# A change to a kernel

A Trainium2 kernel in raw Bass. Each change is traced through the code before it is run; then its result is given, and at the end why.

## The inputs

From the reference program:

~~~python
kernel_name = 'mk_gnn_preln_d4_gnn_r16_3ef119'
~~~

The reference program's inputs, by name, type and shape:

~~~text
x: float32 [6250, 128]
src: int32 [100000]
dst: int32 [100000]
edge_attr_32: float32 [100000, 32]
edge_attr_32_n2: float32 [100000, 32]
edge_attr_64: float32 [100000, 64]
edge_attr_64_n2: float32 [100000, 64]
edge_type_16: int32 [100000]
edge_weight: float32 [100000]
L0_gnn_eps: float32 [1]
L1_gnn_W_node: float32 [128, 128]
L1_gnn_b_node: float32 [128]
L1_gnn_conv_weight: float32 [3, 128, 128]
L1_gnn_w_ih: float32 [384, 128]
L1_gnn_w_hh: float32 [384, 128]
L1_gnn_b_ih: float32 [384]
L1_gnn_b_hh: float32 [384]
L2_gnn_weight: float32 [8, 128, 128]
L2_gnn_comp: float32 [16, 8]
L2_gnn_attn_w1: float32 [320, 128]
L2_gnn_attn_b1: float32 [128]
L2_gnn_attn_w2: float32 [128, 1]
L2_gnn_attn_b2: float32 [1]
L2_gnn_update: float32 [128, 128]
L3_gnn_W: float32 [128, 128]
L3_gnn_b: float32 [128]
~~~

## The kernel

This version passes the check below. Parts that the changes do not touch are left out, as marked.

~~~python
from contextlib import ExitStack, nullcontext
import concourse.bass as bass
from concourse import mybir
ALU = mybir.AluOpType
ACT = mybir.ActivationFunctionType
AX = mybir.AxisListType
F32 = mybir.dt.float32
BF16 = mybir.dt.bfloat16
I32 = mybir.dt.int32
U32 = mybir.dt.uint32
P = 128
D = 128
N = 6250
E = 100000
GN = 4
NG = -(-N // (P * GN))
NT = NG * GN
NP = NT * P
BLK = -(-N // P)
PAD_NODE = BLK * P - 1
R, B = 16, 8
LAYERS = 3
# ... lines 23 to 25 left out
BANK = 512
LN_EPS = 1e-5
TB = 112
NB = 7
ET = TB * NB
EP = ET * P
FULL = E // P
REST = E - FULL * P
# ... lines 34 to 43 stand in the diff
EW_N = E // EW_P
# ... lines 45 to 51 stand in the diff
C_MAX = (TB * P + (CH - 1) * BLK) // CH
T3_TB, T3_NB = 99, 8
T3 = T3_TB * T3_NB
S3 = T3 + BLK - 1
FULL3 = S3 // RD
ASIDE = T3 * KC
B4 = 4
HALF = NRD // 2
CHUNKS = NB * KC
PASS_L0, PASS_L1, PASS_L2, PASS_L3 = 0, 1, 1 + LAYERS, 2 + LAYERS
PASS_PLACE = PASS_L1
# ... lines 63 to 69 stand in the diff
def tile_at(step):
# ... lines 71 to 77 stand in the diff
        def sb(name, shape, dt=F32):
            return ctx.enter_context(nc.sbuf_tensor(name, shape, dt))
        def sem(name):
            return ctx.enter_context(nc.semaphore(name))
        def dram(name, shape, dt=F32):
            return nc.dram_tensor(name, shape, dt, kind="Internal").ap()
# ... lines 84 to 97 stand in the diff
        ident = sb("ident", [P, P])
        before = sb("before", [P, P])
        before_b = sb("before_b", [P, P], BF16)
# ... lines 101 to 107 stand in the diff
        tcol3 = sb("tcol3", [T3_TB, T3_NB])
        thr3 = sb("thr3", [T3_TB, T3_NB])
        X = sb("X", [P, NT, D])
        HNA = sb("HNA", [P, NT, W1])
        HN = HNA[:, :, 0:D]
        HTA = sb("HTA", [P, NT * W1])
        HT = HTA[:, 0:NP]
        acc3 = HTA[:, :].rearrange("p (t c) -> p t c", c=W1)
        HG = sb("HG", [P, GN, D])
        HS = sb("HS", [P, GN, D])
        gate = sb("gate", [P, T3_NB * SW // 2])
# ... lines 119 to 124 left out
        nbias = sb("nbias", [P, NT])
# ... lines 126 to 151 stand in the diff
        rows0 = 4 * EW_C * DE + EW_N
        rows = HTA[0:TB, rows0:rows0 + 2 * NB * P].rearrange("p (k b c) -> p k b c", k=2, b=NB)
# ... lines 154 to 182 stand in the diff
        pre_w = gate[0:BLK, 3 * BANK:3 * BANK + NB * P].rearrange("s (b c) -> s b c", b=NB)
        hi_f = gate[:, 0:ET]
# ... lines 185 to 190 left out
        rel3 = hs_t
        ix_d = ix_src
        b3_i = w_l[:, :].bitcast(I32)
        key3 = sb("key3", [T3_TB, T3_NB])
# ... lines 195 to 206 left out
        L3_rows = big[:, 0:SC * P].rearrange("p (c x) -> p c x", c=SC)
        bounds_w = big[0:BLK, SC * P:(SC + 2) * P].rearrange("s (k c) -> s k c", k=2)
        bb3 = gate[:, 0:S3]
        of_b3 = gate[0:BLK, S3:2 * S3]
        own3 = gate[:, S3:2 * S3]
        end3 = gate[:, 2 * S3:3 * S3]
# ... lines 213 to 218 stand in the diff
        b_hh = sb("b_hh", [P, 3])
# ... lines 220 to 231 left out
        aw2 = sb("aw2", [R, D])
        ab2 = sb("ab2", [R, 1])
# ... lines 234 to 240 stand in the diff
        s_iota = sem("s_iota")
# ... lines 242 to 247 left out
        s_tabc = sem("s_tabc")
        s_x = [sem(f"s_x{k}") for k in range(XC)]
        s_w = sem("s_w")
        s_rdy = sem("s_rdy")
        s_tr = sem("s_tr")
# ... lines 253 to 258 stand in the diff
        s_ews = sem("s_ews")
        s_qst = sem("s_qst")
        s_qld = [sem("s_qld0"), sem("s_qld1")]
        s_qrdy = sem("s_qrdy")
# ... lines 263 to 265 left out
        s_pl = sem("s_pl")
# ... lines 267 to 274 left out
        s_sct = [sem(f"s_sct{q}") for q in range(4)]
# ... lines 276 to 282 left out
        s_g = [sem(f"s_g{u}") for u in range(RD)]
        s_mm = sem("s_mm")
# ... lines 285 to 290 left out
        s_hst = sem("s_hst")
# ... lines 292 to 304 left out
        s_aw = sem("s_aw")
        s_gs = sem("s_gs")
# ... lines 307 to 322 left out
        def stores(phase):
            return b("hst", phase)
# ... lines 325 to 330 left out
        def rounds(eng, r0, r1):
            return nullcontext(r0) if r1 == r0 + 1 else eng.Fori(r0, r1)
        def group(t, g):
# ... lines 334 to 339 stand in the diff
            for c in range(c0, c1):
                t = i * GN + c // 4
                if t < BLK:
# ... lines 343 to 348 stand in the diff
        def _(sp):
            for s in (s_hst, *s_ts):
                sp.sem_inc(s, 16)
            sp.wait_ge(s_pad, 1)
            for k in range(XC - 1):
                at = slice(k * XT, (k + 1) * XT)
# ... lines 355 to 390 left out
                .then_inc(s_zd, 16)
# ... lines 392 to 402 stand in the diff
                at = bass.ds(c * EW_C, EW_C)
                sp.dma_start(za[:, q, 0, :, :], z_dram[:, at, :]).then_inc(s_ewl[q], 16)
                sp.dma_start(za[:, q, 1, :, :], e_dram[:, at, :]).then_inc(s_ewl[q], 16)
# ... lines 406 to 413 left out
            def h_store(phase, src, ready, at):
                with sp.Fori(0, NG) as i:
                    sp.wait_ge(ready, i + at + 1)
# ... lines 417 to 432 stand in the diff
            t_out = t_rows.rearrange("(t p r) d -> p t (r d)", p=P, r=R)
            def table_out(h):
                def step(i):
                    for t in range(i * GN + 2 * h, min(BLK, i * GN + 2 * h + 2)):
                        for e in range(2):
                            sp.wait_ge(s_te[e], 1 + 2 * (t + 1))
                        sp.dma_start(t_out[:, t, :], t_buf[t % 2]).then_inc(s_ts[t % 2], 16)
                return step
            def rows_out(i):
# ... lines 442 to 447 stand in the diff
                sp.wait_ge(s_a6, b("a6", N3) + i + 1)
                sp.dma_start(out_of[:, bass.ds(i * GN, GN), :], HS[:]).then_inc(s_hst, 16)
            sp.wait_ge(s_a6, b("a6", N3) + NG)
# ... lines 451 to 453 left out
        def _(pool):
# ... lines 455 to 470 left out
            nc.gpsimd.iota(thr3[:], [[KC * T3_TB, T3_NB]], base=KC - 1, channel_multiplier=KC,
# ... lines 472 to 482 stand in the diff
                nc.gpsimd.tensor_tensor(rstd[:, at], var_e[:, at], mhalf[:], ALU.pow).then_inc(s_rs, 1)
                pool.wait_ge(s_rs, b("ln", phase) + i + 1)
                nc.gpsimd.tensor_tensor(nbias[:, at], nmean[:, at], rstd[:, at], ALU.mult).then_inc(s_ln, 1)
            placed = [0]
            def scatter(n):
                for c in range(placed[0], min(CHUNKS, placed[0] + n)):
                    v, k = divmod(c, KC)
                    nc.gpsimd.indirect_dma_start(
                        by_src, bass.IndirectOffsetOnAxis(ap=cix[:, c:c + 1], axis=0),
# ... lines 492 to 506 stand in the diff
                deviation(N0, i)
                if i < SC:
                    gather(E_w[:, i, :], ew_flat.rearrange("(t c) -> t c", c=P), tix[:, i:i + 1]).then_inc(s_tg[1], 16)
# ... lines 510 to 516 stand in the diff
                    pool.wait_ge(s_cix, done)
# ... lines 518 to 524 left out
            for c in range(2):
                gather(erps[:, c * D:(c + 1) * D], h_rows, eix_u[:, c:c + 1]).then_inc(s_eg, 16)
# ... lines 527 to 532 stand in the diff
                pool.wait_ge(s_sct[q], 16 * (CHUNKS // 4))
# ... lines 534 to 545 stand in the diff
            def unit():
                units[0] += 1
                pe.wait_ge(s_rdy, units[0])
# ... lines 549 to 567 stand in the diff
            def staircase(k0, k1, tb, nb, steps):
# ... lines 569 to 578 left out
            def by_step(k, of):
                for c in range(SC):
                    last = nc.tensor.transpose(two[:, k, c * P:(c + 1) * P], of(c), ident[:])
                return last
            def by_edge(k, tiles):
                unit()
                for t in range(NB):
                    at = t * TB if t < 4 else BANK + (t - 4) * TB
                    last = nc.tensor.transpose(two[:, k, at:at + TB], tiles[:, t, :], ident[0:TB, 0:TB])
                last.then_inc(s_tr, 1)
            def turn(dst, src, done):
                for j in range(GN):
                    last = nc.tensor.transpose(ps[:, dst, j * P:(j + 1) * P], src(j), ident[:])
                last.then_inc(done, 1)
            def new_h(j):
                return dS[:, j * P:(j + 1) * P]
# ... lines 595 to 607 stand in the diff
                nc.tensor.transpose(ps[:, 5, l * D:(l + 1) * D], ih_raw[:, l, :], ident[:])
                nc.tensor.transpose(ps[:, 6, l * D:(l + 1) * D], hh_raw[:, l, :], ident[:])
            nc.tensor.transpose(ps[:, 7, 0:D], l3_raw, ident[:]).then_inc(s_tr, 1)
# ... lines 611 to 670 left out
            def ordered_half(k, h, i):
                for rr in range(HALF):
                    one_round(k, h * HALF + rr, D, lambda r, u, rr=rr: order(i, rr, u))
            for l in range(LAYERS):
                pe.wait_ge(s_a10, b("a10", G0 + l))
# ... lines 676 to 686 stand in the diff
                added((k + 1) * S)
# ... lines 688 to 743 left out
            for k in range(2):
                mm(two[:, 2 + k, 0:BANK], bounds_w[:, k, :], of_b3[:, 0:BANK])
                last = mm(two[:, 2 + k, BANK:S3], bounds_w[:, k, :], of_b3[:, BANK:S3])
# ... lines 747 to 753 stand in the diff
                pe.wait_ge(s_a7, b("a7", N2) + i)
                for j in range(GN):
                    last = mm(ps[:, 0, j * D:(j + 1) * D], HT[:, bass.ds((i * GN + j) * P, P)], upd[:])
# ... lines 757 to 774 left out
        def _(dve):
# ... lines 776 to 783 left out
                def turn(self, i, steps):
                    self.k, self.at = 0, i * steps
                def leave(self, turns, steps):
                    assert self.k == steps
                    self.base, self.k, self.at = self.base + turns * steps, 0, 0
# ... lines 789 to 793 left out
            def signal(s):
                V.memset(note[:, noted[0]:noted[0] + 1], 0.0).then_inc(s, 1)
                noted[0] += 1
            units = [0]
            def ready(ins):
                ins.then_inc(s_rdy, 1)
            def unit_done():
                units[0] += 1
                dve.wait_ge(s_tr, units[0])
# ... lines 803 to 814 left out
            V.tensor_scalar(ident[:], irow[:], icol[:], None, ALU.is_equal)
# ... lines 816 to 835 stand in the diff
                for j in range(GN):
# ... lines 837 to 849 left out
            for i in range(NG):
                if i * GN % XT == 0:
                    k = min(i * GN // XT, XC - 1)
# ... lines 853 to 867 stand in the diff
            with dve.Fori(0, NG) as i:
                dve.wait_ge(s_hg, b("ln", LN0) + i + 1)
                V.scalar_tensor_tensor(xg3(i), group(HN, i), eps1[:], xg3(i), ALU.mult, ALU.add).then_inc(s_init, 1)
# ... lines 871 to 882 left out
            def one_round(k, r, ahead, acc, n, of, weight, blocks, extra=None, steps=RD):
                _, at_b = nc.values_load_multi_w_load_instructions(
                    blocks[0:1, bass.ds(r * RD, steps)], engines=[mybir.EngineType.DVE],
                    min_val=0, max_val=BLK - 1,
                    skip_runtime_bounds_check_because="a block of the staircase lies in 0 to BLK - 1 by its construction")
                for u in range(steps):
                    s = r * RD + u
                    if u < ahead:
                        build(k, (u + LEAD) % MR, s + LEAD, of, weight)
                    dve.wait_ge(s_mm, k * S + s + 1)
                    dve.wait_ge(s_add, SLOTS + k * S + s)
                    to = acc[:, bass.ds(at_b[u], 1), 0:n].rearrange("p t d -> p (t d)")
                    V.tensor_tensor(to, to, ps[:, u % SLOTS, 0:n], ALU.add).then_inc(s_add, 1)
# ... lines 896 to 905 stand in the diff
                link(V.tensor_reduce(ew_r[:], za[:, q, 0, :, :], AX.X, ALU.add))
                V.tensor_copy(ew_t[:, bass.ds(c * EW_C, EW_C)], ew_r[:]).then_inc(s_ewc, 1)
# ... lines 908 to 918 left out
            gather_pass(PASS_L0, 0, SORT_AT, X, D, rel, w_l, b_i)
# ... lines 920 to 926 stand in the diff
            link(V.tensor_copy(rows[:, 1], rows_i[:, 1]))
# ... lines 928 to 937 stand in the diff
            V.tensor_copy(ihT, ps[:, 5, 0:3 * D])
# ... lines 939 to 959 left out
            def lanes(t, n, m):
                return t.rearrange("s (b c) -> s b c", c=1).broadcast_to((n, t.shape[1], m))
# ... lines 962 to 973 left out
            V.tensor_copy(pre_w, lanes(c_pre[:], BLK, P))
# ... lines 975 to 986 stand in the diff
            dve.wait_ge(s_tg[1], 16 * SC)
# ... lines 988 to 1005 left out
            def place(r, u):
# ... lines 1007 to 1013 left out
# ... lines 1014 to 1025 stand in the diff
                    V.tensor_copy(pos[:, bass.ds(j * PB, PB)], pos_f[:]).then_inc(s_pos, 1)
            def places(j, q):
                at = bass.ds(j * B4, B4)
# ... lines 1029 to 1032 left out
                def over(t):
                    return t[:, bass.ds(v, 1), :].broadcast_to((P, KC, HB))
# ... lines 1035 to 1048 left out
            for l in range(LAYERS):
# ... lines 1050 to 1067 left out
                else:
                    def order_and_relation(r, u, k=k):
# ... lines 1070 to 1075 stand in the diff
                ph = G0 + l
# ... lines 1077 to 1123 left out
            ready(V.tensor_scalar(adiag[:], ident[0:R, 0:R], alog[:, 1:2], None, ALU.mult))
# ... lines 1125 to 1144 stand in the diff
            V.memset(G[:, :, D:W1], 1.0)
            lead_in(PASS_L2, rel, None)
# ... lines 1147 to 1159 stand in the diff
            unit_done()
# ... lines 1161 to 1163 left out
            link(V.tensor_scalar(own3, own3, icol[:], None, ALU.is_le))
# ... lines 1165 to 1184 stand in the diff
                dve.wait_ge(s_a3, b("a3", N2) + i + 1)
                for j in range(GN):
                    at = bass.ds(i * GN + j, 1)
                    ins = V.scalar_tensor_tensor(tS[:, j * D:(j + 1) * D], ps[:, 0, j * D:(j + 1) * D],
# ... lines 1189 to 1197 left out
            lead_in(PASS_L3, rel3, None)
            dve.wait_ge(s_zero, 1 + NG * (LAYERS + 1))
            with dve.Fori(0, FULL3) as r:
                one_round(PASS_L3, r, RD, acc3, W1, rel3, None, b3_i)
            one_round(PASS_L3, FULL3, 0, acc3, W1, rel3, None, b3_i, steps=S3 - FULL3 * RD)
            dve.wait_ge(s_add, SLOTS + PASS_L3 * S + S3)
            link(V.tensor_scalar(inv_s[:], acc3[:, :, D], 1.0, None, ALU.max))
            link(V.reciprocal(inv_s[:], inv_s[:]))
            def n3_y(i):
                dve.wait_ge(s_a1, b("a1", N3) + i)
                for j in range(GN):
                    at = bass.ds(i * GN + j, 1)
                    ins = V.scalar_tensor_tensor(HG[:, j, :], acc3[:, at, 0:D].rearrange("p t d -> p (t d)"),
# ... lines 1211 to 1213 left out
            def n3_out(i):
# ... lines 1215 to 1217 left out
                for j in range(GN):
                    ins = V.tensor_tensor(HS[:, j, :], ps[:, 0, j * D:(j + 1) * D], b3[:], ALU.add)
# ... lines 1220 to 1223 left out
        def _(act):
# ... lines 1225 to 1236 left out
            act.dma_start(key_i[0:FULL - (NB - 1) * TB, NB - 1:NB],
                         lasts[(NB - 1) * TB:FULL, P - 1:P], allow_slow_non_contiguous=True).then_inc(s_key, 16)
            def tile_table(to, name):
# ... lines 1240 to 1253 stand in the diff
                    if free:
# ... lines 1255 to 1303 left out
            for l in range(LAYERS):
# ... lines 1305 to 1342 left out
                else:
                    unrolled([(0, copy_in(ph)), (4, table_odd(0)), (0, gates_rz), (4, table_odd(1)), (0, gate_n),
# ... lines 1345 to 1355 stand in the diff
                A.copy(HTA[:, lo:hi], zf[:, 0:1].broadcast_to((P, hi - lo))).then_inc(s_zero, 1)
# ... lines 1357 to 1378 left out
~~~

## The check

Each version is built for the chip and then run in the instruction-level simulator with its race detector on. The run must end, and the outputs must be finite and agree with the reference within bounds. A version can fail by a data race, a semaphore race, a deadlock, NaN or inf, wrong values, a read of memory that it has not written, or a refusal by the build. The simulator fills memory that was never written with NaN and refuses most reads of bytes that still belong to an earlier tile.

## Change 1, to the kernel above

~~~diff
--- before.py
+++ after.py
@@ -34,10 +34,14 @@
 S = ET + BLK - 1
 RD = 32
 NRD = S // RD
+RING = 64
+FEED = ET // RD
+ROW_B, ROW_SLOT = 0, 32
+QA = 16
 SC = 7
 SW = SC * P
-LEAD = 8
-MR = 16
+LEAD = 4
+MR = 8
 SLOTS = 4
 W1 = D + 1
 EW_P, EW_C = 125, 16
@@ -45,7 +49,6 @@
 EW_CHUNKS = EW_N // EW_C
 PB = 8
 PLACES = ET // PB
-QB = 16
 CH = 4
 KC = P // CH
 HB = BLK + 1
@@ -63,7 +66,7 @@
 PASS_ORDER = {PASS_L1 + 1: (0, 4), PASS_L1 + 2: (4, NB)}
 SORT_AT = 1
 PLACE_AT = 1
-KEY3_AT, LIST3_AT = 8, 14
+KEY3_AT, LIST3_AT, LAST_AHEAD = 8, 14, 22
 XT, XC = 3 * GN, 4
 LN0, N0, G0, G1, G2, N2, N3 = range(7)
 SCT = {G0: 0, G1: 5, G2: 13}
@@ -71,7 +74,7 @@
     t = step * 2 * TB // (HALF * RD)
     return t if (step + 1) * 2 * TB // (HALF * RD) > t else None
 def gnn_kernel(nc, a, out):
-    assert S == NRD * RD
+    assert S == NRD * RD and BLK + 8 <= RING <= BLK + RD and RING & RING - 1 == 0
     assert NB * C_MAX <= ASIDE and C_MAX <= P * KC and T3 * KC + NB * P * KC < 1 << 17
     assert NRD % 2 == 0 and T3_TB <= P
     with ExitStack() as ctx:
@@ -84,14 +87,13 @@
         h_rows = dram("h_rows", (NP, D))
         t_rows = dram("t_rows", (BLK * P * R, D))
         tab_i = dram("tab_i", (ET, 3 * P), I32)
-        tab_w = dram("tab_w", (ET, P))
+        tab_d = dram("tab_d", (ET, 2 * P), I32)
         ew_flat = dram("ew_flat", (EP,))
         q_flat = dram("q_flat", (ET * BLK,))
         by_src = dram("by_src", (ASIDE + NB * P * KC, CH))
         ps = ctx.enter_context(nc.psum_tensor("ps", [P, 8, BANK], F32))
         two = ps[:, :, :].rearrange("p (k b) c -> p k (b c)", b=2)
         irow = sb("irow", [P, P])
-        irow_b = sb("irow_b", [P, P], BF16)
         srow = sb("srow", [P, SW])
         tcol = sb("tcol", [P, NB])
         icol = sb("icol", [P, 1])
@@ -101,7 +103,6 @@
         ones = sb("ones", [P, P])
         ones_b = sb("ones_b", [P, P], BF16)
         zf = sb("zf", [P, P])
-        cst = sb("cst", [2, 3, P], I32)
         before4 = sb("before4", [BLK, HB])
         ccol = sb("ccol", [P, KC])
         aside = sb("aside", [P, NB])
@@ -126,26 +127,24 @@
         mhalf = sb("mhalf", [P, GN])
         inv_s = sb("inv_s", [P, NT])
         big = sb("big", [P, R * D])
-        G = sb("G", [P, RD, W1])
+        G = sb("G", [P, RING, W1])
         M = sb("M", [P, MR, P])
         g_flat = G[:, :, :].rearrange("p u c -> p (u c)")
-        m_flat = M[:, :, :].rearrange("p u c -> p (u c)")
+        cst = g_flat[0:2, 0:3 * P].bitcast(I32).rearrange("p (k c) -> p k c", k=3)
         rel = sb("rel", [P, S])
-        ix_src = sb("ix_src", [P, S3], U32)
-        ix_t = sb("ix_t", [P, S], U32)
+        ix_src = sb("ix_src", [P, T3], U32)
         w_l = sb("w_l", [P, S3])
         b_i = sb("b_i", [P, S], I32)
-        rl = sb("rl", [P, S], BF16)
+        rl = sb("rl", [P, ET], BF16)
         key_i = sb("key_i", [P, NB], I32)
         key_f = sb("key_f", [P, NB])
         tix = sb("tix", [P, SC], U32)
         cmp = gate[:, :].bitcast(BF16).rearrange("p (b s) -> p b s", s=SW)
-        T = HTA[:, 0:SC * 3 * P].rearrange("p (c x) -> p c x", c=SC)
+        T = HTA[:, 0:SC * 2 * P].rearrange("p (c x) -> p c x", c=SC)
         T_i = T.bitcast(I32)
-        T_w = gate[:, 0:SC * P].rearrange("p (c x) -> p c x", c=SC)
         E_w = gate[:, BANK:BANK + SC * P].rearrange("p (c x) -> p c x", c=SC)
-        bb = m_flat[:, 0:S]
-        src_s = m_flat[:, S:2 * S]
+        bb = g_flat[:, RD * W1:RD * W1 + S]
+        tau = g_flat[:, RD * W1 + S:RD * W1 + 2 * S]
         za = HTA[0:EW_P, 0:4 * EW_C * DE].rearrange("p (q k c d) -> p q k c d", q=2, k=2, d=DE)
         ew_t = HTA[0:EW_P, 4 * EW_C * DE:4 * EW_C * DE + EW_N]
         ew_r = sb("ew_r", [EW_P, EW_C])
@@ -154,29 +153,33 @@
         rows_i = rows.bitcast(I32)
         hs_row = gate[0:TB, 0:NB * P].rearrange("p (b c) -> p b c", b=NB)
         hs_i = hs_row.bitcast(I32)
+        src_row = gate[0:TB, 2 * NB * P:3 * NB * P].rearrange("p (b c) -> p b c", b=NB)
+        rl_row = src_row
+        rl_i = rl_row.bitcast(I32)
+        src_f = gate[:, 3 * NB * P:3 * NB * P + ET]
         hs_eq = gate[0:TB, NB * P:NB * P + NB * P // 2].bitcast(BF16).rearrange("p (b c) -> p b c", b=NB)
         hs_t = sb("hs_t", [P, S3])
-        pk = sb("pk", [P, S])
+        pk = sb("pk", [P, ET])
         pos = sb("pos", [P, ET], I32)
+        ix_t = pos[:].bitcast(U32)
         cnt = sb("cnt", [TB, 2 * NRD, NB])
-        Q = sb("Q", [TB, NB, BLK])
+        Q = gate[0:TB, 5 * BANK:5 * BANK + NB * BLK].rearrange("p (b h) -> p b h", b=NB)
         c_i = sb("c_i", [BLK, NB], I32)
         c_f = sb("c_f", [BLK, NB])
         c_all = sb("c_all", [BLK, 1])
         c_rest = sb("c_rest", [BLK, NB])
         c_pre = sb("c_pre", [BLK, NB])
         starts = sb("starts", [P, NB, HB])
-        shift = sb("shift", [P, NB, HB])
+        shift = gate[:, 6 * BANK:6 * BANK + NB * HB].rearrange("p (b h) -> p b h", b=NB)
         jump = sb("jump", [P, NB, HB])
         first3 = sb("first3", [P, BLK])
         bounds = sb("bounds", [BLK, 2])
         cix = sb("cix", [P, CHUNKS], U32)
         chunks = sb("chunks", [P, NB, P])
-        sorting = sb("sorting", [P, QB * BLK * 2 + PB * BLK + PB * BLK * 2])
-        Qb = sorting[:, 0:2 * QB * BLK].rearrange("p (q c) -> p q c", q=2)
-        pq = sorting[:, 2 * QB * BLK:(2 * QB + 2 * PB) * BLK].rearrange("p (q c) -> p q c", q=2)
-        oh = sorting[:, (2 * QB + 2 * PB) * BLK:(2 * QB + 3 * PB) * BLK].bitcast(BF16) \
-            .rearrange("p (q c) -> p q c", q=2)
+        sorting = sb("sorting", [P, 4 * B4 * P])
+        Qb = sorting[:, 0:2 * PB * BLK].rearrange("p (q c) -> p q c", q=2)
+        pq = sorting[:, 2 * PB * BLK:4 * PB * BLK].rearrange("p (q c) -> p q c", q=2)
+        oh = sorting[:, 4 * PB * BLK:5 * PB * BLK].bitcast(BF16).rearrange("p (q c) -> p q c", q=2)
         pos_f = sb("pos_f", [P, PB])
         wide = big[0:BLK, 0:2 * NB * P].rearrange("s (k b c) -> s k b c", k=2, b=NB)
         all_w = big[0:BLK, 2 * NB * P:2 * NB * P + P]
@@ -213,6 +216,7 @@
         pk3 = gate[:, 2 * S3:3 * S3].bitcast(I32)
         low3 = gate[:, 3 * S3:4 * S3].bitcast(I32)
         low3_f = gate[:, 2 * S3:3 * S3]
+        tau3 = gate[:, 3 * S3:4 * S3]
         hhT = sb("hhT", [P, 3 * D])
         wc = sb("wc", [P, LAYERS, 3 * D])
         b_ih = sb("b_ih", [P, 3])
@@ -234,7 +238,9 @@
         ahid = tS[0:R, 0:2 * D].rearrange("p (k d) -> p k d", k=2)
         alog = sb("alog", [R, 2])
         a_l = pk
-        by_rel = sorting[:, 0:RD * R].rearrange("p (s r) -> p s r", r=R)
+        by_rel = sorting[:, 0:4 * QA * R].rearrange("p (k s r) -> p k s r", k=4, r=R)
+        rows3 = sorting[0:T3_TB, 4 * QA * R:4 * QA * R + T3_NB * P].rearrange("p (b c) -> p b c", b=T3_NB)
+        ix3_i = gate[:, 0:T3].bitcast(I32)
         adiag = sb("adiag", [R, R])
         alpha = sb("alpha", [P, R])
         note = sb("note", [P, 16])
@@ -253,6 +259,8 @@
         s_tix = sem("s_tix")
         s_tg = [sem("s_tg0"), sem("s_tg1"), sem("s_tg2")]
         s_list = sem("s_list")
+        s_ix = sem("s_ix")
+        s_rows3 = sem("s_rows3")
         s_rows = sem("s_rows")
         s_ewl = [sem("s_ewl0"), sem("s_ewl1")]
         s_ewc = sem("s_ewc")
@@ -334,6 +342,8 @@
             return t[:, bass.ds(g * GN, GN), :]
         def feat(g):
             return HT[:, bass.ds(g * GN * P, GN * P)]
+        def uses(u):
+            return -(-(ET - u) // RD)
         def bank(k, n=GN * P):
             return ps[:, k, 0:n]
         def table_parts(i, c0, c1):
@@ -343,6 +353,7 @@
                     yield t, c % 4
         PARTS = ((0, 4), (4, 10), (10, 16))
         N_LOADS = 26
+        TABLES = 14
         block = ctx.enter_context(nc.Block())
         rows_of = h_rows.rearrange("(t p) d -> p t d", p=P)
         @block.sync
@@ -392,11 +403,8 @@
             with sp.Fori(0, NG) as i:
                 sp.wait_ge(s_hg, b("ln", LN0) + i + 1)
                 sp.dma_start(rows_of[:, bass.ds(i * GN, GN), :], group(HN, i)).then_inc(s_hst, 16)
-            sp.wait_ge(s_tabc, 16 * 12)
             sp.wait_ge(s_list, 1)
-            for k in range(2):
-                sp.dma_start(rows_i[:, k], tab_i[:, k * P:(k + 1) * P].rearrange("(b p) c -> p b c", p=TB)) \
-                    .then_inc(s_rows, 16)
+            sp.dma_start(rl_i, tab_i[:, 2 * P:3 * P].rearrange("(b p) c -> p b c", p=TB)).then_inc(s_rows, 16)
             z_dram = a["edge_attr_64_n2"].rearrange("(p c) d -> p c d", p=EW_P)
             e_dram = a["edge_attr_64"].rearrange("(p c) d -> p c d", p=EW_P)
             def ew_load(c, q):
@@ -417,16 +425,15 @@
                     sp.dma_start(rows_of[:, bass.ds(i * GN, GN), :], src(i)).then_inc(s_hst, 16)
             h_store(N0, lambda i: HS[:], s_a6, b("a6", N0))
             sp.wait_ge(s_qrdy, 1)
-            sp.dma_start(q_flat.rearrange("(b p h) -> p b h", p=TB, h=BLK), Q[:]).then_inc(s_qst, 16)
+            sp.dma_start(q_flat.rearrange("(b p h) -> p b h", p=TB, h=BLK), Q).then_inc(s_qst, 16)
             sp.wait_ge(s_qst, 16)
-            q_of = q_flat.rearrange("(j c) -> j c", c=QB * BLK)
+            q_of = q_flat.rearrange("(j c) -> j c", c=PB * BLK)
             def q_load(j, q):
-                sp.dma_start(Qb[:, q, :], q_of[bass.ds(j, 1), :].broadcast_to((P, QB * BLK))) \
+                sp.dma_start(Qb[:, q, :], q_of[bass.ds(j, 1), :].broadcast_to((P, PB * BLK))) \
                     .then_inc(s_qld[q], 16)
-            for q in range(2):
-                q_load(q, q)
-            for j in range(2, ET // QB):
-                sp.wait_ge(s_pl, (j - 1) * (QB // PB))
+            for j in range(PLACES):
+                if j >= 2:
+                    sp.wait_ge(s_pl, j - 1)
                 q_load(j, j % 2)
             for l in range(LAYERS - 1):
                 h_store(G0 + l, lambda i: HS[:], s_a6, b("a6", G0 + l))
@@ -442,6 +449,10 @@
                 sp.wait_ge(s_hg, b("ln", G2) + i + 1)
                 sp.dma_start(rows_of[:, i * GN:(i + 1) * GN, :], HG[:]).then_inc(s_hst, 16)
             unrolled([(4, table_out(0)), (2, rows_out), (4, table_out(1))])
+            for q in range(4):
+                sp.wait_ge(s_sct[q], 16 * (CHUNKS // 4))
+            sp.dma_start(rows3, by_src[0:ASIDE].rearrange("(b p c) k -> p b (c k)", b=T3_NB, p=T3_TB)) \
+                .then_inc(s_rows3, 16)
             h_store(N2, lambda i: group(HN, i), s_hg, b("ln", N2))
             out_of = out[0:NN_FULL * P].rearrange("(t p) d -> p t d", p=P)
             with sp.Fori(0, NG - 1) as i:
@@ -472,11 +483,13 @@
                            allow_small_or_imprecise_dtypes=True).then_inc(s_iota, 1)
             def gather(to, table, ix):
                 return nc.gpsimd.indirect_dma_start(to, None, table, bass.IndirectOffsetOnAxis(ap=ix, axis=0))
-            def gather_pass(k, s0, s1, table, ix):
-                for s in range(s0, s1):
-                    if s % 4 == 0 and k * S + s + 4 - RD > 0:
-                        pool.wait_ge(s_mm, k * S + s + 4 - RD)
-                    gather(G[:, s % RD, 0:D], table, ix[:, s:s + 1]).then_inc(s_g[s % RD], 16)
+            def gather_pass(k, t0, t1, table, ix):
+                for t in range(t0, t1):
+                    if t % 4 == 0 and t + 3 >= RING:
+                        pool.wait_ge(s_mm, k * S + t + 3 - RING + BLK)
+                    elif t % 4 == 0 and t >= RD:
+                        pool.wait_ge(s_mm, k * S + t + 4 - RD)
+                    gather(G[:, t % RING, 0:D], table, ix[:, t:t + 1]).then_inc(s_g[t % RD], 16)
             def deviation(phase, i):
                 at = slice(i * GN, (i + 1) * GN)
                 pool.wait_ge(s_var, b("ln", phase) + i + 1)
@@ -492,15 +505,16 @@
                         chunks[:, v, k * CH:(k + 1) * CH], None).then_inc(s_sct[c % 4], 16)
                 placed[0] = min(CHUNKS, placed[0] + n)
             pool.wait_ge(s_tix, 1)
-            pool.wait_ge(s_tabc, 16 * 12)
+            pool.wait_ge(s_tabc, 16 * TABLES)
             for i in range(NG):
                 if i < SC:
-                    gather(T_i[:, i, :], tab_i, tix[:, i:i + 1]).then_inc(s_tg[0], 16)
-                    gather(T_w[:, i, :], tab_w, tix[:, i:i + 1]).then_inc(s_tg[0], 16)
+                    gather(T_i[:, i, :], tab_d, tix[:, i:i + 1]).then_inc(s_tg[0], 16)
                 deviation(LN0, i)
+            pool.wait_ge(s_ix, 1)
+            pool.wait_ge(s_hst, 16 * stores(N0))
+            gather_pass(PASS_L0, 0, RD // 2, h_rows, ix_src)
             pool.wait_ge(s_list, 1)
-            pool.wait_ge(s_hst, 16 * stores(N0))
-            gather_pass(PASS_L0, 0, S, h_rows, ix_src)
+            gather_pass(PASS_L0, RD // 2, ET, h_rows, ix_src)
             pool.wait_ge(s_ews, 32)
             pool.wait_ge(s_cnt, 1)
             for i in range(NG):
@@ -510,7 +524,7 @@
             for l in range(LAYERS):
                 ph = G0 + l
                 pool.wait_ge(s_hst, 16 * stores(ph))
-                gather_pass(PASS_L1 + l, 0, S, h_rows, ix_src)
+                gather_pass(PASS_L1 + l, 0, ET, h_rows, ix_src)
                 if PASS_L1 + l in PASS_ORDER:
                     done = PASS_ORDER[PASS_L1 + l][1]
                     pool.wait_ge(s_zd, 16)
@@ -527,6 +541,7 @@
             scatter(CHUNKS)
             for q in range(2):
                 pool.wait_ge(s_ts[q], 16 * (1 + (BLK + 1 - q) // 2))
+            pool.wait_ge(s_ix, 2)
             gather_pass(PASS_L2, 0, LIST3_AT * RD - RD, t_rows, ix_t)
             pool.wait_ge(s_tix, 2)
             for q in range(4):
@@ -534,12 +549,12 @@
             for c in range(SC):
                 gather(L3_rows[:, c, :], by_src[0:ASIDE].rearrange("(t c) k -> t (c k)", c=KC),
                        tix[:, c:c + 1]).then_inc(s_tg[2], 16)
-            gather_pass(PASS_L2, LIST3_AT * RD - RD, S, t_rows, ix_t)
+            gather_pass(PASS_L2, LIST3_AT * RD - RD, ET, t_rows, ix_t)
             for i in range(NG):
                 deviation(N2, i)
-            pool.wait_ge(s_list, 2)
+            pool.wait_ge(s_ix, 3)
             pool.wait_ge(s_hst, 16 * stores(N3))
-            gather_pass(PASS_L3, 0, S3, h_rows, ix_d)
+            gather_pass(PASS_L3, 0, T3, h_rows, ix_d)
         @block.tensor
         def _(pe):
             units = [0]
@@ -549,19 +564,29 @@
             def mm(dst, lhsT, rhs, start=True, stop=True):
                 return nc.tensor.matmul(dst, lhsT, rhs, start=start, stop=stop, skip_group_check=True)
             def one_round(k, r, n, extra=None, steps=RD):
+                slots = b_i if k != PASS_L3 else b3_i
+                tiles = ET if k != PASS_L3 else T3
+                _, at_g = nc.values_load_multi_w_load_instructions(
+                    slots[ROW_SLOT:ROW_SLOT + 1, bass.ds(r * RD, steps)], engines=[mybir.EngineType.PE],
+                    min_val=0, max_val=RING - 1,
+                    skip_runtime_bounds_check_because="a slot is a tile's number modulo RING")
                 for u in range(steps):
                     s = r * RD + u
-                    if k == PASS_L2:
-                        pe.wait_ge(s_gs, s + 1)
-                    else:
-                        pe.wait_ge(s_g[u], 16 * (k * NRD + r + 1))
+                    if not (isinstance(s, int) and s >= tiles):
+                        if k == PASS_L2:
+                            pe.wait_ge(s_gs, s + 1)
+                        else:
+                            pe.wait_ge(s_g[u], 16 * (k * uses(u) + r + 1))
                     pe.wait_ge(s_add, k * S + s + 1)
                     pe.wait_ge(s_m, k * S + s + 1)
-                    mm(ps[:, u % SLOTS, 0:n], M[:, u % MR, :], G[:, u, 0:n]).then_inc(s_mm, 1)
+                    rows_u = G[:, bass.ds(at_g[u], 1), 0:n].rearrange("p t d -> p (t d)")
+                    mm(ps[:, u % SLOTS, 0:n], M[:, u % MR, :], rows_u).then_inc(s_mm, 1)
                     if extra:
                         extra(r, u)
             def gather_pass(k, r0, r1, n, extra=None):
-                with rounds(pe, r0, r1) as r:
+                with rounds(pe, r0, min(r1, FEED)) as r:
+                    one_round(k, r, n, extra)
+                for r in range(max(r0, FEED), r1):
                     one_round(k, r, n, extra)
             def added(steps):
                 pe.wait_ge(s_add, SLOTS + steps)
@@ -595,13 +620,15 @@
             for s in (s_a1, s_a3, s_a5, s_a9, s_pm):
                 pe.sem_inc(s, 1)
             staircase(0, 4, TB, NB, S)
+            by_edge(2, src_row)
             unit()
-            for k in range(3):
+            for k in range(2):
                 last = by_step(k, lambda c: T[:, c, k * P:(k + 1) * P])
-            by_step(3, lambda c: T_w[:, c, :]).then_inc(s_tr, 1)
+            last.then_inc(s_tr, 1)
             gather_pass(PASS_L0, 0, SORT_AT, D)
             by_edge(2, rows[:, 0])
             by_edge(3, hs_row)
+            by_edge(2, rl_row)
             unit()
             for l in range(LAYERS):
                 nc.tensor.transpose(ps[:, 4, l * D:(l + 1) * D], conv_raw[:, l, :], ident[:])
@@ -676,11 +703,10 @@
                 k = PASS_L1 + l
                 if k == PASS_PLACE:
                     gather_pass(k, 0, PLACE_AT, D)
-                    gather_pass(k, PLACE_AT, NRD - 1, D, place)
-                    gather_pass(k, NRD - 1, NRD, D, place)
+                    gather_pass(k, PLACE_AT, NRD, D, place)
                 elif k == PASS_L1 + 1:
-                    with pe.Fori(0, 2) as i:
-                        ordered_half(k, i, i)
+                    for h in range(2):
+                        ordered_half(k, h, h)
                 else:
                     for h in range(2):
                         ordered_half(k, h, 2 + h)
@@ -747,7 +773,11 @@
             last.then_inc(s_tr, 1)
             gather_pass(PASS_L2, KEY3_AT, LIST3_AT, W1)
             unit()
-            by_step(2, lambda c: L3_rows[:, c, :]).then_inc(s_tr, 1)
+            by_step(2, lambda c: L3_rows[:, c, :])
+            for t in range(T3_NB):
+                at = t * T3_TB if t < 5 else BANK + (t - 5) * T3_TB
+                last = nc.tensor.transpose(two[:, 3, at:at + T3_TB], rows3[:, t, :], ident[0:T3_TB, 0:T3_TB])
+            last.then_inc(s_tr, 1)
             gather_pass(PASS_L2, LIST3_AT, NRD, W1)
             added((PASS_L2 + 1) * S)
             def n2_mm(i):
@@ -816,20 +846,25 @@
             V.tensor_scalar(before[:], irow[:], icol[:], None, ALU.is_gt)
             V.tensor_scalar(before_b[:], irow[:], icol[:], None, ALU.is_gt)
             V.tensor_scalar(before4[:], irow[0:BLK, 0:HB], icol[0:BLK, :], 4.0, ALU.is_gt, ALU.mult)
-            link(V.tensor_copy(irow_b[:], irow[:]))
-            def steps_of(key, tb, nb, steps, k0, k1, to_b, to_bb):
+            link(V.memset(note[:], 0.0))
+            def steps_of(key, tb, nb, steps, k0, k1, to_b, to_bb, tau):
                 for t in range(nb):
                     ins = V.tensor_scalar(cmp[0:tb, t, :], srow[0:tb, :], key[0:tb, t:t + 1], None, ALU.is_gt)
                 ready(ins)
                 unit_done()
                 V.tensor_scalar(tix[:], ps[:, k1, 0:SC], float(tb * nb - 1), None, ALU.min).then_inc(s_tix, 1)
                 link(V.scalar_tensor_tensor(to_bb, two[:, k0, 0:steps], -1.0, srow[:, 0:steps], ALU.mult, ALU.add))
-                link(V.tensor_copy(to_b, to_bb))
+                V.tensor_copy(to_b[ROW_B:ROW_B + 32, :], to_bb[ROW_B:ROW_B + 32, :])
+                at = slice(ROW_SLOT, ROW_SLOT + 32)
+                link(V.scalar_tensor_tensor(tau[at, 0:steps], to_bb[at, :], -1.0, srow[at, 0:steps],
+                                            ALU.mult, ALU.add))
+                link(V.tensor_copy(to_b[at, :], tau[at, 0:steps]))
+                link(V.tensor_single_scalar(to_b[at, :], to_b[at, :], RING - 1, ALU.bitwise_and))
             dve.wait_ge(s_key, 32)
             link(V.tensor_single_scalar(key_i[0:TB, :], key_i[0:TB, :], 7, ALU.logical_shift_right))
             link(V.tensor_copy(key_f[0:TB, :], key_i[0:TB, :]))
             link(V.tensor_tensor(key_f[0:TB, :], key_f[0:TB, :], tcol[0:TB, :], ALU.add))
-            steps_of(key_f, TB, NB, S, 0, 4, b_i[:], bb)
+            steps_of(key_f, TB, NB, S, 0, 4, b_i, bb, tau)
             def norm_step(ph, i):
                 norm.turn(i, 2)
                 dve.sem_inc(s_hold[1], 1)
@@ -853,15 +888,17 @@
                     dve.wait_ge(s_x[k], 16 if k < XC - 1 else 32)
                 norm_step(LN0, i)
             norm.leave(NG, 2)
-            dve.wait_ge(s_tg[0], 16 * 2 * SC)
-            ready(V.tensor_copy(T, T_i))
+            dve.wait_ge(s_rows, 32)
+            ready(V.tensor_copy(src_row, rows_i[:, 1]))
+            unit_done()
+            V.tensor_copy(ix_src[:, 0:4 * TB], two[:, 2, 0:4 * TB])
+            link(V.tensor_copy(ix_src[:, 4 * TB:ET], two[:, 2, BANK:BANK + ET - 4 * TB]))
+            signal(s_ix)
+            dve.wait_ge(s_tg[0], 16 * SC)
+            ready(V.tensor_copy(T[:, :, 0:P], T_i[:, :, 0:P]))
             unit_done()
             V.scalar_tensor_tensor(rel[:], bb, -float(P), two[:, 0, 0:S], ALU.mult, ALU.add)
-            link(V.tensor_copy(src_s, two[:, 1, 0:S]))
-            V.tensor_copy(ix_src[:, 0:S], src_s)
-            V.scalar_tensor_tensor(ix_t[:], src_s, float(R), two[:, 2, 0:S], ALU.mult, ALU.add)
-            V.tensor_copy(rl[:], two[:, 2, 0:S])
-            link(V.tensor_copy(w_l[:, 0:S], two[:, 3, 0:S]))
+            link(V.tensor_copy(w_l[:, 0:S], two[:, 1, 0:S]))
             signal(s_list)
             dve.wait_ge(s_w, 16 * N_LOADS)
             link(V.tensor_scalar(eps1[:], eps_c[:], 1.0, None, ALU.add))
@@ -896,10 +933,10 @@
                     if extra:
                         extra(r, u)
             def gather_pass(k, r0, r1, acc, n, of, weight, blocks, extra=None):
-                with rounds(dve, r0, min(r1, NRD - 1)) as r:
+                with rounds(dve, r0, min(r1, FEED)) as r:
                     one_round(k, r, RD, acc, n, of, weight, blocks, extra)
-                if r1 == NRD:
-                    one_round(k, NRD - 1, RD - LEAD, acc, n, of, weight, blocks, extra)
+                for r in range(max(r0, FEED), r1):
+                    one_round(k, r, RD if r < NRD - 1 else RD - LEAD, acc, n, of, weight, blocks, extra)
             def ew_chunk(c, q, turn):
                 dve.wait_ge(s_ewl[q], 32 * (turn + 1))
                 link(V.tensor_tensor(za[:, q, 0, :, :], za[:, q, 0, :, :], za[:, q, 1, :, :], ALU.mult))
@@ -920,7 +957,7 @@
             def from_pair(to, k):
                 V.tensor_copy(to[:, 0:4 * TB], two[:, k, 0:4 * TB])
                 return V.tensor_copy(to[:, 4 * TB:ET], two[:, k, BANK:BANK + ET - 4 * TB])
-            dve.wait_ge(s_rows, 32)
+            dve.wait_ge(s_rows, 48)
             link(V.tensor_single_scalar(hs_i, rows_i[:, 1], 7, ALU.logical_shift_right))
             link(V.tensor_scalar(rows_i[:, 1], rows_i[:, 1], P - 1, P, ALU.bitwise_and, ALU.bitwise_or))
             V.tensor_copy(rows[:, 0], rows_i[:, 0])
@@ -928,10 +965,14 @@
             ready(V.scalar_tensor_tensor(rows[:, 0], rows[:, 0], 2.0 * P, rows[:, 1], ALU.mult, ALU.add))
             link(V.tensor_copy(hs_row, hs_i))
             signal(s_rdy)
+            link(V.tensor_copy(rl_row, rl_i))
             unit_done()
-            from_pair(pk, 2)
+            link(from_pair(pk, 2))
+            signal(s_rdy)
             unit_done()
-            link(from_pair(hs_t, 3))
+            from_pair(hs_t, 3)
+            unit_done()
+            link(from_pair(rl, 2))
             signal(s_rdy)
             unit_done()
             V.tensor_copy(convT, ps[:, 4, 0:3 * D].rearrange("p (l d) -> p l d", l=LAYERS))
@@ -975,12 +1016,12 @@
             link(V.tensor_copy(all_w, c_all[:].broadcast_to((BLK, P))))
             signal(s_rdy)
             unit_done()
-            V.tensor_copy(Q[:], ps[0:TB, 7, 0:NB * BLK].rearrange("p (b h) -> p b h", b=NB)).then_inc(s_qrdy, 1)
+            V.tensor_copy(Q, ps[0:TB, 7, 0:NB * BLK].rearrange("p (b h) -> p b h", b=NB)).then_inc(s_qrdy, 1)
             V.tensor_copy(starts[:], ps[:, 6, 0:NB * HB].rearrange("p (b h) -> p b h", b=NB))
             V.tensor_copy(first3[:], ps[:, 4, 0:BLK])
             V.tensor_copy(bounds[:, 0:1], ps[0:BLK, 4, BLK:HB])
             V.tensor_tensor(bounds[:, 1:2], c_all[:], ps[0:BLK, 4, BLK:HB], ALU.add)
-            link(V.tensor_copy(shift[:], ps[:, 5, 0:NB * HB].rearrange("p (b h) -> p b h", b=NB)))
+            link(V.tensor_copy(shift, ps[:, 5, 0:NB * HB].rearrange("p (b h) -> p b h", b=NB)))
             V.tensor_copy(jump[:, :, 0:1], shift[:, :, 0:1])
             V.tensor_tensor(jump[:, :, 1:BLK], shift[:, :, 1:BLK], shift[:, :, 0:BLK - 1], ALU.subtract)
             link(V.tensor_tensor(jump[:, :, BLK], aside[:], shift[:, :, BLK - 1], ALU.subtract))
@@ -1014,12 +1055,11 @@
                 if u % PB == 0:
                     one_hots(j, v)
                 if u % PB == 6:
-                    q, half = v // 2, v % 2
+                    half = v % 2
                     at = pq[:, half, :]
                     dve.wait_ge(s_rk, j + 1)
-                    dve.wait_ge(s_qld[q], 16 * (i + 1))
-                    V.tensor_tensor(at, ps[:, 4 + half, 0:PB * BLK],
-                                    Qb[:, q, half * PB * BLK:(half + 1) * PB * BLK], ALU.add).then_inc(s_pl, 1)
+                    dve.wait_ge(s_qld[half], 16 * (i * (RD // PB // 2) + v // 2 + 1))
+                    V.tensor_tensor(at, ps[:, 4 + half, 0:PB * BLK], Qb[:, half, :], ALU.add).then_inc(s_pl, 1)
                     dve.wait_ge(s_pl, j + 1)
                     link(V.tensor_tensor(at, at, oh[:, half, :], ALU.mult))
                     link(V.tensor_reduce(pos_f[:], at.rearrange("p (k c) -> p k c", k=PB), AX.X, ALU.add))
@@ -1070,6 +1110,10 @@
                         order(PASS_ORDER[k][0] // 2 + r // HALF, r % HALF, u)
                         if k == PASS_L1 + 2:
                             relation(r, u)
+                            if r == FEED and u == 0:
+                                link(V.tensor_copy(src_f, ix_src[:, 0:ET]))
+                                link(V.scalar_tensor_tensor(ix_t, src_f, float(R), rl[:], ALU.mult, ALU.add))
+                                signal(s_ix)
                     for r in range(NRD):
                         one_round(k, r, RD if r < NRD - 1 else RD - LEAD, *args, order_and_relation)
                     link.leave(1, link.k)
@@ -1125,20 +1169,22 @@
             unit_done()
             link(V.tensor_copy(alpha[:], ps[:, 4, 64:64 + R]))
             link.leave(1, link.k)
-            def attention(r):
-                at = bass.ds(r * RD, RD)
+            def attention(q, to):
+                at = bass.ds(q * QA, QA)
                 def over(t):
-                    return t.rearrange("p (s r) -> p s r", s=1).broadcast_to((P, RD, R))
-                link(V.tensor_tensor(by_rel, lanes(rl[:, at], P, R), over(srow[:, 0:R]), ALU.is_equal))
-                link(V.tensor_tensor(by_rel, by_rel, over(alpha[:]), ALU.mult))
-                V.tensor_reduce(a_l[:, at], by_rel, AX.X, ALU.add).then_inc(s_aw, 1)
+                    return t.rearrange("p (s r) -> p s r", s=1).broadcast_to((P, QA, R))
+                link(V.tensor_tensor(by_rel[:, to], lanes(rl[:, at], P, R), over(srow[:, 0:R]), ALU.is_equal))
+                link(V.tensor_tensor(by_rel[:, to], by_rel[:, to], over(alpha[:]), ALU.mult))
+                V.tensor_reduce(a_l[:, at], by_rel[:, to], AX.X, ALU.add).then_inc(s_aw, 1)
             def attention_ahead(r0):
                 def extra(r, u):
-                    if u == 8 and not (isinstance(r, int) and r + 1 >= NRD):
-                        link.turn(r - r0, 2)
-                        attention(r + 1)
+                    if u % QA == 8:
+                        if u < QA:
+                            link.turn(r - r0, 4)
+                        attention(2 * r + 4 + u // QA, u // QA)
                 return extra
-            attention(0)
+            for q in range(4):
+                attention(q, q)
             link.leave(1, link.k)
             for q in range(2):
                 dve.wait_ge(s_ts[q], 16 * (1 + (BLK + 1 - q) // 2))
@@ -1147,13 +1193,13 @@
             dve.wait_ge(s_zero, 1 + NG * LAYERS)
             args = (HNA, W1, rel, None, b_i)
             gather_pass(PASS_L2, 0, KEY3_AT, *args, attention_ahead(0))
-            link.leave(KEY3_AT, 2)
+            link.leave(KEY3_AT, 4)
             link(V.tensor_tensor(under, first3[0:T3_TB, 1:BLK].rearrange("p (t h) -> p t h", t=1)
                                  .broadcast_to((T3_TB, T3_NB, BLK - 1)),
                                  lanes(thr3[:], T3_TB, BLK - 1), ALU.is_le))
             link(V.tensor_reduce(key3[:], under, AX.X, ALU.add))
             link(V.tensor_tensor(key3[:], key3[:], tcol3[:], ALU.add))
-            steps_of(key3, T3_TB, T3_NB, S3, 2, 6, b3_i, bb3)
+            steps_of(key3, T3_TB, T3_NB, S3, 2, 6, b3_i, bb3, tau3)
             V.tensor_scalar(of_b3, bb3[0:BLK, :], icol[0:BLK, :], None, ALU.is_equal)
             link(V.tensor_scalar(bounds_w, lanes(bounds[:], BLK, P), float(CH), None, ALU.mult))
             signal(s_rdy)
@@ -1165,20 +1211,29 @@
             link(V.scalar_tensor_tensor(own3, end3, icol[:], own3, ALU.is_gt, ALU.mult))
             link.leave(1, link.k)
             gather_pass(PASS_L2, KEY3_AT, LIST3_AT, *args, attention_ahead(KEY3_AT))
-            link.leave(LIST3_AT - KEY3_AT, 2)
+            link.leave(LIST3_AT - KEY3_AT, 4)
             dve.wait_ge(s_tg[2], 16 * SC)
+            dve.wait_ge(s_rows3, 16)
             signal(s_rdy)
             unit_done()
             link(V.tensor_copy(pk3, two[:, 2, 0:S3]))
             link(V.tensor_single_scalar(low3, pk3, 2 * P - 1, ALU.bitwise_and))
-            link(V.tensor_single_scalar(ix_d[:].bitcast(I32), pk3, 8, ALU.logical_shift_right))
             link(V.tensor_copy(low3_f, low3))
             link(V.tensor_tensor(low3_f, low3_f, own3, ALU.mult))
-            link(V.tensor_scalar(rel3[:], low3_f, float(P), None, ALU.subtract))
-            signal(s_list)
+            V.tensor_scalar(rel3[:], low3_f, float(P), None, ALU.subtract)
+            V.tensor_copy(ix3_i[:, 0:5 * T3_TB], two[:, 3, 0:5 * T3_TB])
+            link(V.tensor_copy(ix3_i[:, 5 * T3_TB:T3], two[:, 3, BANK:BANK + 3 * T3_TB]))
+            link(V.tensor_single_scalar(ix_d[:].bitcast(I32), ix3_i, 8, ALU.logical_shift_right))
+            signal(s_ix)
             link.leave(1, link.k)
-            gather_pass(PASS_L2, LIST3_AT, NRD, *args, attention_ahead(LIST3_AT))
-            link.leave(NRD - 1 - LIST3_AT, 2)
+            gather_pass(PASS_L2, LIST3_AT, LAST_AHEAD, *args, attention_ahead(LIST3_AT))
+            link.leave(LAST_AHEAD - LIST3_AT, 4)
+            def last_attention(r, u):
+                if u == 8 and 2 * (r + 2) < ET // QA:
+                    attention(2 * (r + 2), 0)
+            for r in range(LAST_AHEAD, NRD):
+                one_round(PASS_L2, r, RD if r < NRD - 1 else RD - LEAD, *args, last_attention)
+            link.leave(1, link.k)
             dve.wait_ge(s_add, SLOTS + (PASS_L2 + 1) * S)
             def n2_x(i):
                 first.turn(i, 2)
@@ -1240,14 +1295,20 @@
                 act.dma_start(to[0:FULL, :], a[name][0:FULL * P].rearrange("(t c) -> t c", c=P)).then_inc(s_tabc, 16)
                 act.dma_start(to[FULL:FULL + 1, 0:REST],
                              a[name][FULL * P:E].rearrange("(t c) -> t c", t=1)).then_inc(s_tabc, 16)
+            tile_table(tab_d[:, 0:P], "dst")
+            tile_table(tab_d[:, P:2 * P].bitcast(F32), "edge_weight")
+            act.dma_start(tab_d[FULL:FULL + 1, :].rearrange("t (k c) -> t k c", k=2)[:, :, REST:P],
+                         cst[0:1, 1:3, 0:P - REST]).then_inc(s_tabc, 16)
+            act.dma_start(tab_d[FULL + 1:ET, :], cst[:, 1:3, :].rearrange("t k c -> t (k c)")).then_inc(s_tabc, 16)
             for k, name in enumerate(("dst", "src", "edge_type_16")):
                 tile_table(tab_i[:, k * P:(k + 1) * P], name)
-            tile_table(tab_w, "edge_weight")
             act.dma_start(tab_i[FULL:FULL + 1, :].rearrange("t (k c) -> t k c", k=3)[:, :, REST:P],
                          cst[0:1, :, 0:P - REST]).then_inc(s_tabc, 16)
             act.dma_start(tab_i[FULL + 1:ET, :], cst[:, :, :].rearrange("t k c -> t (k c)")).then_inc(s_tabc, 16)
-            act.dma_start(tab_w[FULL:FULL + 1, REST:P], zf[0:1, 0:P - REST]).then_inc(s_tabc, 16)
-            act.dma_start(tab_w[FULL + 1:ET, :], zf[0:ET - FULL - 1, :]).then_inc(s_tabc, 16)
+            act.wait_ge(s_tabc, 16 * TABLES)
+            for k in range(2):
+                act.dma_start(rows_i[:, k], tab_i[:, k * P:(k + 1) * P].rearrange("(b p) c -> p b c", p=TB)) \
+                    .then_inc(s_rows, 16)
             def normalise(ph, dst, free=None):
                 def step(i):
                     hold(s_ln, b("ln", ph) + i + 1)
@@ -1345,11 +1406,15 @@
                               (2, normalise(G2, into_hg, hg_used)), (3, next_copy), (4, table_odd(2))])
             act.wait_ge(s_att, 1)
             A.activation(alog[:, 1:2], alog[:, 0:1], ACT.Sigmoid, bias=ab2[:]).then_inc(s_att, 1)
-            with act.Fori(0, NRD) as r:
-                act.wait_ge(s_aw, r + 1)
-                for u in range(RD):
-                    act.wait_ge(s_g[u], 16 * (PASS_L2 * NRD + r + 1))
-                    A.mul(G[:, u, 0:D], G[:, u, 0:D], a_l[:, bass.ds(r * RD + u, 1)]).then_inc(s_gs, 1)
+            def attend(i, n):
+                for u in range(n):
+                    if u % QA == 0:
+                        act.wait_ge(s_aw, i * (RING // QA) + u // QA + 1)
+                    act.wait_ge(s_g[u % RD], 16 * (PASS_L2 * uses(u % RD) + i * (RING // RD) + u // RD + 1))
+                    A.mul(G[:, u, 0:D], G[:, u, 0:D], a_l[:, bass.ds(i * RING + u, 1)]).then_inc(s_gs, 1)
+            with act.Fori(0, ET // RING) as i:
+                attend(i, RING)
+            attend(ET // RING, ET % RING)
             def clean3(i):
                 lo, hi = i * GN * W1, (i + 1) * GN * W1
                 act.wait_ge(s_a3, b("a3", N2) + min(NG, i + 2))
~~~

### Trace

1. Hunks in order.
   - Constants: RING=64, FEED=24, QA=16, LEAD/MR 8/16→4/8.
   - Tables: `tab_w` becomes `tab_d`.
   - SBUF: `G` grows to 64 slots. `cst`, `bb` and `tau` move into `G`; `Q`, `shift`, `src_row`, `rl_row` and `src_f` into `gate`; `ix_t` into `pos`. `sorting` shrinks and `rl`/`pk` become per tile.
   - Semaphores: `s_ix`, `s_rows3`.
   - SP: `rl_i` load, `q_load` per PB, `rows3` load.
   - Pool: one gather per tile.
   - PE: slot registers, new transposes.
   - DVE: `steps_of`, `ix_src` by tile, places, `ix_t`, attention by 16, rows3.
   - ACT: table DMAs, `attend`.

2. Constants. BLK=49, ET=784, S=832, NRD=26, T3=792, S3=840. The assert needs 57 <= 64 <= 81, a power of two: it holds.

3. Does step s read the right slot? `to_bb` = s - count, so `tau` = s - bb = count, the tile number, and `bitwise_and` with 63 gives its slot in rows 32..63. DVE still loads row 0. All SBUF inputs of the `tau` instruction start at partition 32, one quadrant. PE's first register load follows `unit()` for the T copy, which DVE issues after the linked writes of `to_b`. For `b3_i`, later units follow `steps_of` too. Ordered.

4. Can a gather overwrite a slot in use? bb is at most 48, so tile t-64 is last read at step t-16. The group t..t+3 waits for `k * S + t + 3 - RING + BLK` = kS+t-12. Tile t+3-64 ends at step t-13, whose completion makes the count t-12. Exact. For t=64: tile 3 ends by step 51, wait 52. For t=780: tile 719 ends by 767, wait 768. No progress cycle: PE at step s needs at most tile s, and its group asks for less than s completed steps.

5. Do two in-flight gathers share one `s_g`? Tile t and t-32 do. For t=32 the wait is s_mm >= kS+4, so steps 0..3 and their `s_g` waits have passed. From t=64 the t-12 wait is stronger. Counts: `uses(u)` is 25 for u<16, else 24. Round 23 asks k*uses+24; round 24 is a Python integer, asks k*25+25 for u<16, and skips s>=784. L3 has 792 tiles: u=16..23 ask 5*24+25, which is supplied. The PE calls for L3 are in left-out lines; through `gather_pass` they stop their loop at FEED, and nothing printed contradicts that.

6. Do pass starts overwrite live slots? Later passes first wait for `s_hst` or `s_ts` data derived from the previous pass. In L0, `cst` occupies slots 0..2, and Pool first waits 16*14. The DMAs are five tables times two plus four = 14. `bb` and `tau` start at slot 32; before `s_list` Pool writes only slots 0..15. The last `bb` reader (`rel`) precedes `s_list`. Closed.

7. Index production. `rows_i` is loaded by ACT after s_tabc 224, with `s_rows` 32. DVE copies src into `gate` 1792:2688 (over `cmp`, whose PE readers finished at `unit_done`). PE `by_edge(2, src_row)` writes banks 4 and 5 after `tix` was read. DVE fills `ix_src` columns 0:448 and 448:784, then signals `s_ix`. The third `s_rows` DMA follows `s_list`, itself after the 32 wait, so the 48 is unambiguous, and it overwrites `src_row` only after its transpose. `T` is 7*256 columns, written whole; weight stays raw float. The fill of `cst` planes 1 and 2, which now pad dst and weight, is left out.

8. Handshake after L0's first round. DVE sends rows ready, hs ready, then copies `rl_row`, drains two[2] into `pk`, and signals. PE does `by_edge` 2, 3, 2, then `unit()`. DVE takes three `unit_done`s and signals again before banks 4..7 are reused. Both sides match in number, and bank 4/5 is drained before the rl transpose.

9. M ring. Build s+4 writes slot (s+4)%8, last read by step s-4; the previous iteration waited for s_mm >= kS+s. Safe. The final round has ahead 28, building up to 831.

10. Sorting and Q. `Qb` 0:784, `pq` 784:1568, `oh` 1568:1960, inside 2048. `q_load(j)` waits s_pl >= j-1, place j-2's read. DVE waits 16*(2i + v//2 + 1), which is j//2+1 loads on that half; for j=97, 49 loads. `Q` in `gate` 2560:2903, `shift` 3072:3422 and `pre_w` 1536:2432 are disjoint.

11. Does `ix_t` destroy live `pos`? It is written at round 24 of L1+2. Half index 3 covers tiles 672 on, of which 112 exist; 224 tiles take 416 steps, so the last is near step 208, around round 19. Printed lines give `pos` no later reader. `src_f` 2688:3472 lies clear of `hi_f`. Pool waits `s_ix` 2 before L2. In L2 `ix_src` becomes `ix_d` after all its gathers, and `s_ix` 3 precedes L3.

12. Attention. Prologue q=0..3 uses four separate buffers; rounds 0..21 give 4..47, round 22 gives 48: 49 increments. ACT's last `attend(12, 16)` asks s_aw 49 and s_g 16*(100+25). Four links per turn match `leave(..., 4)`. PE waits `s_gs`, so the Pool wait on `s_mm` also covers ACT's in-place scaling.

13. rows3. SP waits for all four scatter semaphores at 56 DMAs each, then fills `sorting` 1024:2048 beside `by_rel` 0:1024. DVE waits `s_rows3`, then signals PE. Transposes place 5*99=495 columns in bank 6 and 297 in bank 7, as the copies read. `ix3_i` lies on `bb3`, which `b3_i` and `of_b3` have already consumed.

14. Space and scratch. `G` adds 16512 bytes; about 15252 are released, so growth is near 1.3 KB per partition; the total cannot be formed. `note` keeps 16 columns and three more signals are used; ten are printed, others may be left out. The slot register load on PE has the form DVE already uses.

15. Weighing: no printed line produces a failure. The riskiest access is the gather overwrite of a ring slot that PE reads through a register, closed by `pool.wait_ge(s_mm, k * S + t + 3 - RING + BLK)`. Residual doubt lies in left-out lines: L3 on PE, `cst`, `note`, other aliases in `gate`. The forecast is a pass.

Verdict before the run: it passes the check (chance of passing: 75 in 100).

### Result

The version deadlocked.

~~~text
DeadlockException: Deadlock detected!
simulate(): machine quiescent with 6 timeline(s) still parked — deadlock:
  The program has branches, so an instruction said to be still to come may never run.
  Core 0: PE is stuck at I-84792 (FusedRegOps, just before kernel.py:565): s_m (Sem153) is 4996 and must be >= 4997. Everything found on this core that adds to it has run; DVE I-78119 (TensorScalarPtr, kernel.py:912) is the last in program order.
  Core 0: SP is stuck at I-82599 (FusedRegOps, just before kernel.py:460): s_a6 (Sem201) is 40 and must be >= 41. DVE I-78250 (TensorTensor, kernel.py:1276) would add 1, but comes 28 instructions after I-78193, where DVE is stuck; 12 more instructions would add to it.
  Core 0: ACT is stuck at I-82532 (TensorCopy, kernel.py:1340): s_a1 (Sem196) is 53 and must be >= 54. PE I-46668 (Matmult, kernel.py:616) would add 1, but comes 15 instructions after I-84792, where PE is stuck; 12 more instructions would add to it.
  Core 0: PL is stuck at I-82583 (EventSemaphore, just after kernel.py:485): barrier_Pool_Activation_PE_DVE_SP_gather (Sem96) is 0 and must be >= 4. PE I-82576 (Drain, just after kernel.py:565) would add 1, but comes 142 instructions after I-84792, where PE is stuck; 3 more instructions would add to it.
  Core 0: DVE is stuck at I-78193 (EventSemaphore, just before kernel.py:932): s_mm (Sem186) is 4996 and must be >= 4997. PE I-46634 (Matmult, kernel.py:565) would add 1, but comes 1 instruction after I-84792, where PE is stuck; 3 more instructions would add to it.
~~~

## Trying a fix

PE is parked on `s_m`, 4996 against 4997, and DVE on `s_mm`, the same numbers. `PASS_L3` is 5 and `S` is 832, so the pass starts at 4160 and PE lacks the matrix of its step 836. DVE builds `LEAD` steps ahead: `lead_in` likely gives steps 0 to 3, and the loop over `FULL3` = 26 rounds builds up to 831 + 4 = 835. The tail has 840 - 832 = 8 steps but is called with `ahead` 0, right only while `LEAD` was 8. The line `LEAD = 4` set this off: builds 836 to 839 are never issued. A repair must supply four builds in the tail, `S3 - FULL3 * RD - LEAD`. The other printed last rounds already use `RD - LEAD`; restoring `LEAD` would undo part of the change.

~~~diff
--- before.py
+++ after.py
@@ -1255,5 +1255,5 @@
             with dve.Fori(0, FULL3) as r:
                 one_round(PASS_L3, r, RD, acc3, W1, rel3, None, b3_i)
-            one_round(PASS_L3, FULL3, 0, acc3, W1, rel3, None, b3_i, steps=S3 - FULL3 * RD)
+            one_round(PASS_L3, FULL3, S3 - FULL3 * RD - LEAD, acc3, W1, rel3, None, b3_i, steps=S3 - FULL3 * RD)
             dve.wait_ge(s_add, SLOTS + PASS_L3 * S + S3)
             link(V.tensor_scalar(inv_s[:], acc3[:, :, D], 1.0, None, ALU.max))
~~~

The tail now builds steps 836 to 839 at `u` 0 to 3, into slots 4 to 7 of `M`, last read by steps 828 to 831, whose `s_mm` counts DVE has awaited. `s_m` then reaches 4160 + 840 and PE can finish. No buffer grows. The risk is a second fault behind the deadlock, in the N3 phase or in the values, which are compared only at the end; most of the kernel has already run, so a pass is likely. Chance of passing: 88 in 100.

The patched version passed the check.

The run confirms the cause: every wait is now met and the outputs agree; the patched version was not run on a chip. The patch cures the fault by issuing the four missing builds. It adds no wait and gives up nothing of the change. What `lead_in` supplies was a guess at left-out lines, marked likely, though the count in the message fits it. The printed lines show no second place to mend.

## Why change 1 failed

The rule is that a pass must build as many matrices as it has steps, since each step waits for its own count with `pe.wait_ge(s_m, k * S + s + 1)`. It comes from the code's own waits. Before the change, `LEAD` equalled the 8 steps of the tail, so the full rounds had already built all of them and an ahead of 0 was exactly right.

A chip would hang too: the Trainium skill's page "Debugging Trainium Hangs" lists unsatisfiable semaphore waits as a cause. Not run on a chip.

The trace in hindsight. Step 9 went wrong. It took up the new LEAD and MR, checked that `M` slots are not overwritten early, and closed on "The final round has ahead 28, building up to 831". That covers only the 832-step passes, where the ahead value is the expression `RD - LEAD`. The tail of the last pass is printed outside the diff with a literal 0, and the step did not count its builds.

Step 5 did handle the 792 tiles of this pass, but only for `s_g`. The progress argument in step 4 considered gathers alone and never asked whether `s_m` reaches its last value. Step 15 therefore ranked the ring slot as the riskiest place and wrongly found no failure.

To carry over. When a change alters a lookahead constant such as `LEAD`, count the builds against the steps in every pass, including tail calls outside the diff whose literal argument silently depended on the old value.
